# A change to a kernel

A Trainium2 kernel in Tile. Each change is traced through the code before it is run; then its result is given, and at the end why.

## The reference

~~~python
import numpy as np
import jax
import jax.numpy as jnp
def _softmax(x, axis=-1):
    return jax.nn.softmax(x, axis=axis)
def _gelu(x):
    return jax.nn.gelu(x, approximate=True)
def _silu(x):
    return jax.nn.silu(x)
def _sigmoid(x):
    return jax.nn.sigmoid(x)
def _layernorm(x, axis=-1, eps=1e-05):
    m = jnp.mean(x, axis=axis, keepdims=True)
    v = jnp.var(x, axis=axis, keepdims=True)
    return (x - m) / jnp.sqrt(v + eps)
def _scatter_add(tgt, idx, src, axis=0):
    return tgt.at[idx].add(src)
def _segment_sum(src, seg, n):
    return jax.ops.segment_sum(src, seg, n)
kernel_name = 'mk_cond_resid_d1_seqx_r2_4806c4'
def setup_inputs(seed: int=0):
    np.random.seed(seed)
    _w = jnp.asarray
    def _rec_inputs():
        import jax
        import jax.numpy as jnp
        _rk = jax.random.key(seed)
        x = 0.000341 + 1 * jax.random.normal(jax.random.fold_in(_rk, 1), (4, 1024, 512), jnp.float32)
        _lenS = 1024 - jax.random.randint(jax.random.fold_in(_rk, 7), (4,), 0, max(1, 1024 // 4) + 1, jnp.int32)
        _lenS2 = 1024 - jax.random.randint(jax.random.fold_in(_rk, 8), (4,), 0, max(1, 1024 // 4) + 1, jnp.int32)
        cond_512 = -0.003599 + 1.01223 * jax.random.normal(jax.random.fold_in(_rk, 11), (4, 256), jnp.float32)
        return (x, cond_512)
    x, cond_512 = _rec_inputs()
    def _L0_cond_setup():
        import jax, jax.numpy as jnp
        import numpy as np
        B, L, D = (8, 1024, 512)
        key = jax.random.key(seed)
        k0, k1, k2, k3 = jax.random.split(key, 4)
        hidden0 = jax.random.normal(k0, (B, D // 2), dtype=jnp.float32)
        hidden1 = jax.random.normal(k1, (B, D // 2), dtype=jnp.float32)
        x = jax.random.normal(k2, (B, L, D), dtype=jnp.float32)
        W = jax.random.normal(k3, (3 * D, D), dtype=jnp.float32) * (1.0 / np.sqrt(3 * D))
        b = jnp.zeros((D,), dtype=jnp.float32)
        return {'hidden0': hidden0, 'hidden1': hidden1, 'x': x, 'W': W, 'b': b}
    _L0_cond_all = _L0_cond_setup()
    _L0_cond_in = {k: v for k, v in _L0_cond_all.items() if k in ('W', 'b')}
    del _L0_cond_all
    return {'x': x, 'cond_512': cond_512, 'L0_cond_W': _L0_cond_in['W'], 'L0_cond_b': _L0_cond_in['b']}
def reference(x, cond_512, L0_cond_W, L0_cond_b):
    import jax
    import jax.numpy as jnp
    def _L0_cond_ref(hidden0, hidden1, x, W, b):
        import jax, jax.numpy as jnp
        import numpy as np
        B, L, D = (8, 1024, 512)
        hidden = jnp.concatenate([hidden0, hidden1], axis=-1)
        x_mean = jnp.mean(x, axis=1, keepdims=True)
        ones_L = jnp.ones((1, L, 1), dtype=x.dtype)
        fused = jnp.concatenate([x, x_mean * ones_L, hidden[:, None, :] * ones_L], axis=-1)
        relation = jax.nn.relu(jnp.einsum('bld,do->blo', fused, W) + b)
        return relation
    x = x + _L0_cond_ref(cond_512, cond_512, x, L0_cond_W, L0_cond_b)
    return x
_drawn_inputs = setup_inputs
def setup_inputs(seed=0):
    import zlib
    import numpy as np
    out = dict(_drawn_inputs(seed))
    spreads = {'L0_cond_b': (0.0, 0.1)}
    factors = {}
    for name, (base, spread) in spreads.items():
        noise = np.random.default_rng([zlib.crc32(name.encode()), seed]).standard_normal(out[name].shape)
        drawn = base * np.exp(spread * noise) if base else spread * noise
        out[name] = jnp.asarray(drawn.astype(out[name].dtype))
    for name, factor in factors.items():
        out[name] = (out[name] * factor).astype(out[name].dtype)
    return out
~~~

## The kernel

This version passes the check below.

~~~python
from contextlib import ExitStack
import concourse.bass as bass
import concourse.tile as tile
from concourse import mybir
from concourse.masks import make_identity
from concourse._compat import with_exitstack
F32 = mybir.dt.float32
F32R = mybir.dt.float32r
BF16 = mybir.dt.bfloat16
AF = mybir.ActivationFunctionType
ALU = mybir.AluOpType
AX = mybir.AxisListType
PSUM = bass.MemoryType.PSUM
N_WARM = 11
@with_exitstack
def kernel_body(
    ctx: ExitStack,
    tc: tile.TileContext,
    x: bass.AP,
    cond: bass.AP,
    W: bass.AP,
    b: bass.AP,
    out: bass.AP,
):
    nc = tc.nc
    B, L, D = x.shape
    H = cond.shape[1]
    P = 128
    Q = 32
    NQ = P // Q
    J = D // P
    KH = H // P
    T = 512
    NB = T // Q
    GR = L // T
    NG = B * GR
    HT = T // 2
    HB = NB // 2
    NZ = 6
    LEAD = 11
    const = ctx.enter_context(tc.tile_pool(name="const", bufs=1))
    zpool = ctx.enter_context(tc.tile_pool(name="zpool", bufs=NZ))
    spool = ctx.enter_context(tc.tile_pool(name="spool", bufs=J + LEAD))
    small = ctx.enter_context(tc.tile_pool(name="small", bufs=2))
    rpool = ctx.enter_context(tc.tile_pool(name="rpool", bufs=4))
    opool = ctx.enter_context(tc.tile_pool(name="opool", bufs=2))
    ps_o = ctx.enter_context(tc.tile_pool(name="ps_o", bufs=6, space=PSUM))
    ps_x = ctx.enter_context(tc.tile_pool(name="ps_x", bufs=2, space=PSUM))
    ctx.enter_context(tc.manual_schedule())
    xv = x.rearrange("r (g n t) (i d) -> (r g) i t n d", t=Q, n=NB, i=NQ)
    ov = out.rearrange("r (g n t) (i d) -> (r g) i t n d", t=Q, n=NB, i=NQ)
    Wv = W.rearrange("(s i j a) o -> s i a j o", i=NQ, j=J, a=Q)
    def quarter(i):
        return slice(i * Q, (i + 1) * Q)
    ident = const.tile([P, P], F32, name="ident")
    make_identity(nc, ident)
    zs = {}
    def load_x(g, n0=0, n1=NB, engines=(nc.sync,) * 4):
        if g not in zs:
            zs[g] = zpool.tile([P, NB, P], F32, tag="z", name=f"z{g}")
        for i in range(NQ):
            engines[i].dma_start(out=zs[g][quarter(i), n0:n1], in_=xv[g, i, :, n0:n1])
    def load_w(w, s, j0=0, j1=J, engines=(nc.sync,) * 4):
        for i in range(NQ):
            engines[i].dma_start(out=w[quarter(i), j0:j1], in_=Wv[s, i, :, j0:j1])
    both = (nc.sync, nc.sync, nc.scalar, nc.scalar)
    w_x = const.tile([P, J, D], F32, name="w_x")
    w_mean = const.tile([P, J, D], F32, name="w_mean")
    load_x(0, 0, HB, both)
    load_w(w_x, 0, 0, J // 2, both)
    load_w(w_x, 0, J // 2, J)
    c_sb = const.tile([B, H], F32, name="c_sb")
    nc.gpsimd.dma_start(out=c_sb, in_=cond)
    bT = const.tile([P, J], F32, name="bT")
    for i in range(NQ):
        nc.gpsimd.dma_start(
            out=bT[quarter(i)], in_=b.rearrange("(i j a) -> i a j", i=NQ, j=J)[i]
        )
    load_x(0, HB, NB)
    load_x(1)
    load_w(w_mean, 1)
    w_cond = const.tile([P, 2, KH * D], F32, name="w_cond")
    nc.sync.dma_start(
        out=w_cond.rearrange("p s (h o) -> p s h o", h=KH),
        in_=W[2 * D : 3 * D].rearrange("(s h p) o -> p s h o", p=P, h=KH),
    )
    for g in range(2, NZ):
        load_x(g)
    warm = const.tile([P, T], BF16, name="warm")
    nc.vector.memset(warm, 0.0)
    ones = const.tile([P, 1], F32, name="ones")
    nc.vector.memset(ones, 1.0)
    table_warm = const.tile([P, 1], F32, name="table_warm")
    nc.scalar.activation(table_warm, ones, AF.Relu)
    pw = ps_x.tile([P, T], F32, tag="aux", name="pw")
    pt = pw[:, : KH * B].rearrange("p (h b) -> p h b", h=KH)
    cT = const.tile([P, KH, B], F32, name="cT")
    def warm_up(n):
        for _ in range(n):
            nc.tensor.matmul(
                pw[:, KH * B :], lhsT=warm[:, :P], rhs=warm[:, KH * B :], start=True, stop=True
            )
    warm_up(N_WARM - 4)
    for h in range(KH):
        nc.tensor.matmul(
            pt[:, h, :], lhsT=c_sb[:, h * P : (h + 1) * P], rhs=ident[:B, :B],
            start=True, stop=True,
        )
    warm_up(4)
    quarters = const.tile([P, NQ, Q], F32, name="quarters")
    w_hi = const.tile([P, J, D], F32R, name="w_hi")
    w_lo = const.tile([P, J, D], F32R, name="w_lo")
    def given(t):
        return t.rearrange("p (i c a) -> p c i a", i=NQ, c=J)
    def reordered(t):
        return t.rearrange("p (c i a) -> p c i a", c=J, i=NQ)
    def split_w_hi(eng, j):
        out_, in_ = reordered(w_hi[:, j, :]), given(w_x[:, j, :])
        if eng is nc.scalar:
            eng.activation(out_, in_, AF.Copy)
        else:
            eng.tensor_copy(out_, in_)
    def split_w_lo(eng, j):
        eng.tensor_tensor(
            reordered(w_lo[:, j, :]),
            given(w_x[:, j, :]),
            reordered(w_hi[:, j, :].bitcast(F32)),
            ALU.subtract,
        )
    xT, hi, lo, sums = {}, {}, {}, {}
    NS = GR + 1
    def prep_tiles(g):
        r, s = divmod(g, GR)
        if s == 0:
            sums[r] = small.tile([P, J, NS], F32, tag="sums", name=f"sums{r}")
            if r:
                nc.gpsimd.memset(sums[r], 0.0)
        hi[g], lo[g] = [], []
    def turn(g, j, t0=0, t1=T):
        if not t0:
            if g > 1:
                xT[g, j] = ps_x.tile([P, T], F32, tag="aux", name=f"xT{g}_{j}")
            elif not j:
                first = opool.tile([P, J, T], F32, tag="o", name=f"xT{g}")
                for k in range(J):
                    xT[g, k] = first[:, k, :]
            hi[g].append(spool.tile([P, T], F32R, tag="hi", name=f"hi{g}_{j}"))
            lo[g].append(spool.tile([P, T], F32R, tag="lo", name=f"lo{g}_{j}"))
        nc.vector.transpose(
            xT[g, j][:, t0:t1].rearrange("p (n t) -> p n t", t=Q),
            zs[g][:, t0 // Q : t1 // Q, j * Q : (j + 1) * Q],
        )
    def split_hi(g, j, t0=0, t1=T):
        r, s = divmod(g, GR)
        if t0:
            s = NS - 1
        nc.scalar.activation(
            hi[g][j][:, t0:t1], xT[g, j][:, t0:t1], AF.Copy,
            accum_out=sums[r][:, j, s : s + 1],
        )
    def split_lo(g, j, t0=0, t1=T):
        nc.vector.tensor_tensor(
            lo[g][j][:, t0:t1], xT[g, j][:, t0:t1], hi[g][j][:, t0:t1].bitcast(F32),
            ALU.subtract,
        )
    wc = const.tile([P, KH * D], F32, name="wc")
    parts, totals = {}, {}
    def cond_weights(eng):
        eng.tensor_tensor(wc, w_cond[:, 0, :], w_cond[:, 1, :], ALU.add)
    def weigh_cond(r, eng):
        terms = small.tile([P, J + KH, D], F32, tag="terms", bufs=1, name=f"terms{r}")
        for k in range(KH):
            nc.scalar.activation(
                terms[:, J + k, :], wc[:, k * D : (k + 1) * D], AF.Copy,
                scale=cT[:, k, r : r + 1],
            )
        eng.tensor_tensor(terms[:, J, :], terms[:, J, :], terms[:, J + 1, :], ALU.add)
        parts[r] = terms
    def total(r):
        tot = small.tile([P, J], F32, tag="tot", name=f"tot{r}")
        nc.vector.tensor_reduce(tot, sums[r], AX.X, ALU.add)
        nc.vector.tensor_scalar(tot, tot, 1.0 / L, None, ALU.mult)
        totals[r] = tot
    def weigh_mean(r):
        for j in range(J):
            nc.scalar.activation(
                parts[r][:, j, :], w_mean[:, j, :], AF.Copy, scale=totals[r][:, j : j + 1]
            )
    def add_up(r, eng):
        t = parts[r]
        eng.tensor_tensor(t[:, 0:2, :], t[:, 0:2, :], t[:, 2:4, :], ALU.add)
        eng.tensor_tensor(t[:, 0, :], t[:, 0, :], t[:, 1, :], ALU.add)
        eng.tensor_tensor(t[:, 0, :], t[:, 0, :], t[:, J, :], ALU.add)
    def add_partitions(r):
        terms = parts[r]
        turned = terms[:, 1, :]
        nc.vector.transpose(turned, terms[:, 0, :])
        s = small.tile([P, D // Q], F32, tag="s", name=f"s{r}")
        nc.vector.tensor_reduce(s, turned.rearrange("p (k a) -> p k a", a=Q), AX.X, ALU.add)
        parts[r] = s
    biases = {}
    def bias_term(r):
        pb = ps_x.tile([P, NQ, J], F32, tag="aux", name=f"pb{r}")
        nc.tensor.matmul(
            pb.rearrange("p i c -> p (i c)"), lhsT=quarters.rearrange("p i a -> p (i a)"),
            rhs=parts.pop(r), start=True, stop=True,
        )
        t = small.tile([P, J], F32, tag="bias", name=f"bias{r}")
        for i in range(NQ):
            q = quarter(i)
            nc.vector.tensor_tensor(t[q], pb[q, i, :], bT[q], ALU.add)
        biases[r] = t
    def bank(g, c):
        return ps_o.tile([P, T], F32, tag="po", name=f"po{g}_{c}")
    def passes(g):
        return ((w_hi, hi[g]), (w_lo, hi[g]), (w_hi, lo[g]))
    def product(po, g, c, t0=0, t1=T):
        n = 0
        for w, v in passes(g):
            for j in range(J):
                nc.tensor.matmul(
                    po[:, t0:t1], lhsT=w[:, j, c * P : (c + 1) * P], rhs=v[j][:, t0:t1],
                    start=(n == 0), stop=(n == 3 * J - 1),
                )
                n += 1
    def product_in_order(pos, order, t0, t1):
        for n, (w, v, j) in enumerate(order):
            for c in range(J):
                nc.tensor.matmul(
                    pos[c][:, t0:t1], lhsT=w[:, j, c * P : (c + 1) * P], rhs=v[j][:, t0:t1],
                    start=(n == 0), stop=(n == len(order) - 1),
                )
    outs, ys = {}, {}
    def keep(g, c, po):
        y = rpool.tile([P, T], F32, tag="kept", name=f"kept{g}_{c}")
        nc.scalar.activation(y, po, AF.Copy)
        return y
    def relu(g, c, po, t0=0, t1=T):
        y = rpool.tile([P, T], F32, tag="y", name=f"y{g}_{c}_{t0}")
        nc.scalar.activation(
            y[:, t0:t1], po[:, t0:t1], AF.Relu, bias=biases[g // GR][:, c : c + 1]
        )
        ys[g, c, t0] = y
    def turn_back(g, c, t0=0, t1=T):
        if g not in outs:
            outs[g] = opool.tile([P, NB, P], F32, tag="o", name=f"o{g}")
        nc.vector.transpose(
            outs[g][:, t0 // Q : t1 // Q, c * Q : (c + 1) * Q],
            ys.pop((g, c, t0))[:, t0:t1].rearrange("p (n t) -> p n t", t=Q),
        )
    def add_x(eng, g, n0, n1, c=None):
        d = slice(0, P) if c is None else slice(c * Q, (c + 1) * Q)
        o = outs[g][:, n0:n1, d]
        eng.tensor_tensor(o, o, zs[g][:, n0:n1, d], ALU.add)
    def store(g, n0=0, n1=NB, engines=(nc.sync,) * 4):
        for i in range(NQ):
            engines[i].dma_start(out=ov[g, i, :, n0:n1], in_=outs[g][quarter(i), n0:n1])
    prep_tiles(0)
    prep_tiles(1)
    for j in range(J):
        turn(0, j, 0, HT)
        split_hi(0, j, 0, HT)
    split_w_hi(nc.vector, 0)
    split_w_hi(nc.scalar, 1)
    split_lo(0, 0, 0, HT)
    split_lo(0, 1, 0, HT)
    split_w_hi(nc.vector, 3)
    split_w_hi(nc.scalar, 2)
    split_lo(0, 2, 0, HT)
    split_lo(0, 3, 0, HT)
    for j in range(J):
        split_w_lo(nc.vector if j < J // 2 else nc.gpsimd, j)
    for j in range(J):
        turn(0, j, HT, T)
        split_hi(0, j, HT, T)
    for j in range(J):
        split_lo(0, j, HT, T)
    nc.vector.tensor_copy(cT, pt)
    pos = [bank(0, c) for c in range(J)]
    product_in_order(
        pos,
        [(w_hi, hi[0], 0), (w_hi, hi[0], 1), (w_hi, lo[0], 0), (w_hi, lo[0], 1)]
        + [(w_hi, hi[0], 3), (w_hi, hi[0], 2), (w_hi, lo[0], 3), (w_hi, lo[0], 2)]
        + [(w_lo, hi[0], j) for j in range(J)],
        0, HT,
    )
    for j in range(J):
        turn(1, j)
        split_hi(1, j)
    split_lo(1, 0)
    total(0)
    for j in range(1, J):
        split_lo(1, j)
    delta = small.tile([P, Q], F32, tag="delta", bufs=1, name="delta")
    nc.vector.tensor_reduce(
        delta, ident.rearrange("p (i a) -> p a i", i=NQ), AX.X, ALU.add
    )
    nc.vector.tensor_copy(quarters, delta.unsqueeze(1).to_broadcast([P, NQ, Q]))
    product_in_order(pos, [(w, v, j) for w, v in passes(0) for j in range(J)], HT, T)
    cond_weights(nc.vector)
    kept = [keep(0, c, pos[c]) for c in range(J)]
    weigh_cond(0, nc.vector)
    weigh_mean(0)
    add_up(0, nc.vector)
    add_partitions(0)
    waiting = [(0, c, kept[c]) for c in range(J)]
    in_sbuf = {(0, c) for c in range(J)}
    ready, turned = [], []
    todo = [(g, j) for g in range(2, NG) for j in range(J)]
    at = {}
    def split_turned(step):
        while turned:
            g, j = turned.pop(0)
            split_lo(g, j)
            if g % GR == GR - 1:
                r = g // GR
                if j == 0:
                    weigh_cond(r, nc.vector if r == 1 else nc.gpsimd)
                elif j == J - 1:
                    total(r)
                    at.setdefault(step + 1, []).append(lambda r=r: weigh_mean(r))
                    eng, n = (nc.vector, 0) if r == 1 else (nc.gpsimd, 3)
                    at.setdefault(step + 2, []).append(lambda r=r, eng=eng: add_up(r, eng))
                    at.setdefault(step + 2 + n, []).append(lambda r=r: add_partitions(r))
                    at.setdefault(step + 3 + n, []).append(lambda r=r: bias_term(r))
    def turn_back_ready():
        while ready:
            g, c = ready.pop(0)
            turn_back(g, c)
            if c == J - 1:
                add_x(nc.gpsimd, g, 0, HB)
                add_x(nc.gpsimd, g, HB, NB)
                store(g)
                if g + NZ < NG:
                    load_x(g + NZ)
    for g in range(1, NG - 1):
        for c in range(J):
            step = g * J + c
            po = bank(g, c)
            product(po, g, c)
            if step == 2 * J - 1:
                bias_term(0)
            for f in at.pop(step, []):
                f()
            fresh = []
            while waiting and waiting[0][0] // GR in biases and len(fresh) < 2:
                g1, c1, po1 = waiting.pop(0)
                relu(g1, c1, po1)
                fresh.append((g1, c1))
            new = 0
            while todo and new < 2 and todo[0][0] * J + todo[0][1] <= step + LEAD:
                g1, c1 = todo.pop(0)
                if c1 == 0:
                    prep_tiles(g1)
                turn(g1, c1)
                split_hi(g1, c1)
                split_turned(step)
                turned.append((g1, c1))
                new += 1
            if not new:
                split_turned(step)
            turn_back_ready()
            ready += fresh
            held = [n for n, (g1, c1, po1) in enumerate(waiting) if not (g1, c1) in in_sbuf]
            if len(held) > 4:
                g1, c1, po1 = waiting[held[0]]
                waiting[held[0]] = (g1, c1, keep(g1, c1, po1))
                in_sbuf.add((g1, c1))
            waiting.append((g, c, po))
    g = NG - 1
    for t0 in (0, HT):
        n0, n1 = t0 // Q, (t0 + HT) // Q
        for c in range(J):
            po = bank(g, c)
            product(po, g, c, t0, t0 + HT)
            turn_back_ready()
            for f in at.pop(g * J + c, []) if not t0 else []:
                f()
            while waiting:
                g1, c1, po1 = waiting.pop(0)
                relu(g1, c1, po1)
                ready.append((g1, c1))
            relu(g, c, po, t0, t0 + HT)
            turn_back(g, c, t0, t0 + HT)
            add_x(nc.vector if t0 and c == J - 1 else nc.gpsimd, g, n0, n1, c)
        store(g, n0, n1, (nc.sync, nc.sync, nc.sync, nc.gpsimd) if t0 else (nc.sync,) * 4)
_INS = ["x", "cond_512", "L0_cond_W", "L0_cond_b"]
_OUTS = [((4, 1024, 512), "float32")]
def kernel(**inputs):
    import numpy as _np
    import concourse.bacc as _bacc
    import concourse.tile as _tile
    from concourse import mybir as _mybir
    from concourse.bass_utils import run_bass_kernel_spmd as _run
    nc = _bacc.Bacc("TRN2", target_bir_lowering=False, num_devices=1)
    arrays, args = {}, []
    for name in _INS:
        a = _np.ascontiguousarray(inputs[name])
        arrays[f"in_{name}_dram"] = a
        args.append(nc.dram_tensor(f"in_{name}_dram", a.shape, _mybir.dt.from_np(a.dtype), kind="ExternalInput").ap())
    for i, (shape, dtype) in enumerate(_OUTS):
        dt = _mybir.dt.from_np(_np.dtype(dtype))
        args.append(nc.dram_tensor(f"out_{i}_dram", shape, dt, kind="ExternalOutput").ap())
    with _tile.TileContext(nc) as tc:
        kernel_body(tc, *args)
    r = _run(nc, [arrays], core_ids=[0])
    return r.results[0]["out_0_dram"]
~~~

## The check

Each version is built for the chip and then run in the instruction-level simulator with its race detector on. The run must end, and the outputs must be finite and agree with the reference within bounds. A version can fail by a data race, a semaphore race, a deadlock, NaN or inf, wrong values, a read of memory that it has not written, or a refusal by the build. The simulator fills memory that was never written with NaN and refuses most reads of bytes that still belong to an earlier tile. Tile gives a tile its slot at its first write; tiles of one tag take their slots in the order in which the code first writes them, while other ready work may be reordered; a deadlock over slots is found when the kernel is built. The race detector takes semaphore waits and drains, with what follows from them, as order. Queue order serves between TensorE's matmuls and transposes, except in the row-tile case below; on another engine it does not order a compute instruction's write after an earlier compute instruction's read, whatever the distance. It also counts as data races, when nothing orders them, two engines on one PSUM bank and 32-partition quadrant, reads included; two matmuls from different row tiles of one tiling mode into one bank and quadrant; and two Pool instructions in which different Q7 cores both read or both write the same 16 partitions, the cores being counted from each operand's start partition. A wait on an engine's compute instruction covers its earlier compute instructions. Most reads of SBUF or PSUM bytes last written under another tensor's name are refused, padding included.

## Change 1, to the kernel above

~~~diff
--- before.py
+++ after.py
@@ -167,14 +167,13 @@
     parts, totals = {}, {}
     def cond_weights(eng):
         eng.tensor_tensor(wc, w_cond[:, 0, :], w_cond[:, 1, :], ALU.add)
-    def weigh_cond(r, eng):
+    def weigh_cond(r):
         terms = small.tile([P, J + KH, D], F32, tag="terms", bufs=1, name=f"terms{r}")
         for k in range(KH):
             nc.scalar.activation(
                 terms[:, J + k, :], wc[:, k * D : (k + 1) * D], AF.Copy,
                 scale=cT[:, k, r : r + 1],
             )
-        eng.tensor_tensor(terms[:, J, :], terms[:, J, :], terms[:, J + 1, :], ALU.add)
         parts[r] = terms
     def total(r):
         tot = small.tile([P, J], F32, tag="tot", name=f"tot{r}")
@@ -190,7 +189,8 @@
         t = parts[r]
         eng.tensor_tensor(t[:, 0:2, :], t[:, 0:2, :], t[:, 2:4, :], ALU.add)
         eng.tensor_tensor(t[:, 0, :], t[:, 0, :], t[:, 1, :], ALU.add)
-        eng.tensor_tensor(t[:, 0, :], t[:, 0, :], t[:, J, :], ALU.add)
+        for k in range(KH):
+            eng.tensor_tensor(t[:, 0, :], t[:, 0, :], t[:, J + k, :], ALU.add)
     def add_partitions(r):
         terms = parts[r]
         turned = terms[:, 1, :]
@@ -297,32 +297,32 @@
     )
     nc.vector.tensor_copy(quarters, delta.unsqueeze(1).to_broadcast([P, NQ, Q]))
     product_in_order(pos, [(w, v, j) for w, v in passes(0) for j in range(J)], HT, T)
-    cond_weights(nc.vector)
     kept = [keep(0, c, pos[c]) for c in range(J)]
-    weigh_cond(0, nc.vector)
-    weigh_mean(0)
-    add_up(0, nc.vector)
-    add_partitions(0)
     waiting = [(0, c, kept[c]) for c in range(J)]
     in_sbuf = {(0, c) for c in range(J)}
     ready, turned = [], []
     todo = [(g, j) for g in range(2, NG) for j in range(J)]
-    at = {}
+    at = {
+        J: [lambda: cond_weights(nc.gpsimd)],
+        J + 1: [lambda: weigh_cond(0), lambda: weigh_mean(0)],
+        J + 2: [lambda: add_up(0, nc.vector), lambda: add_partitions(0)],
+        J + 3: [lambda: bias_term(0)],
+    }
     def split_turned(step):
         while turned:
             g, j = turned.pop(0)
             split_lo(g, j)
             if g % GR == GR - 1:
                 r = g // GR
-                if j == 0:
-                    weigh_cond(r, nc.vector if r == 1 else nc.gpsimd)
-                elif j == J - 1:
+                if j == J - 1:
                     total(r)
-                    at.setdefault(step + 1, []).append(lambda r=r: weigh_mean(r))
                     eng, n = (nc.vector, 0) if r == 1 else (nc.gpsimd, 3)
-                    at.setdefault(step + 2, []).append(lambda r=r, eng=eng: add_up(r, eng))
-                    at.setdefault(step + 2 + n, []).append(lambda r=r: add_partitions(r))
-                    at.setdefault(step + 3 + n, []).append(lambda r=r: bias_term(r))
+                    at.setdefault(step + 1, []).extend(
+                        [lambda: weigh_cond(r), lambda: weigh_mean(r)]
+                    )
+                    at.setdefault(step + 2, []).append(lambda: add_up(r, eng))
+                    at.setdefault(step + 2 + n, []).append(lambda: add_partitions(r))
+                    at.setdefault(step + 3 + n, []).append(lambda: bias_term(r))
     def turn_back_ready():
         while ready:
             g, c = ready.pop(0)
@@ -338,10 +338,6 @@
             step = g * J + c
             po = bank(g, c)
             product(po, g, c)
-            if step == 2 * J - 1:
-                bias_term(0)
-            for f in at.pop(step, []):
-                f()
             fresh = []
             while waiting and waiting[0][0] // GR in biases and len(fresh) < 2:
                 g1, c1, po1 = waiting.pop(0)
@@ -359,6 +355,8 @@
                 new += 1
             if not new:
                 split_turned(step)
+            for f in at.pop(step, []):
+                f()
             turn_back_ready()
             ready += fresh
             held = [n for n, (g1, c1, po1) in enumerate(waiting) if not (g1, c1) in in_sbuf]
~~~

### Trace

1. Hunks in order.
 - `weigh_cond(r)` loses its engine and its add of `terms[:, J]` and `terms[:, J+1]`; tag "terms" (1 slot).
 - `add_up` now adds `t[:, J + k, :]` for k = 0, 1 into `t[:, 0, :]`.
 - The preamble drops `cond_weights`, `weigh_cond(0)`, `weigh_mean(0)`, `add_up(0)` and `add_partitions(0)`. These and `bias_term(0)` move into `at` at steps 4 to 7; `cond_weights` moves to Pool.
 - `split_turned` registers `weigh_cond` together with `weigh_mean`; the lambdas lose their default arguments.
 - In the loop, the call of `at`'s functions moves from just after `product` to after the turns, hence after the `relu` loop. The special `bias_term(0)` goes.

2. Sum of terms. Old: (t0+t2)+(t1+t3)+(t4+t5). New: the same six terms, with t4 and t5 added one after the other. `t` has J+KH = 6 rows, so J+1 = 5 is in bounds. All operands are fp32 in SBUF, which Vector and Pool may both read. Only rounding differs.

3. Do the lambdas see a later `r` or `eng`? Each `split_turned` call has its own frame. In the loop `split_turned(step)` runs before each `turned.append`, so `turned` never holds more than one entry and each call sets `r` at most once. Those values are therefore fixed.

4. Who writes `wc`, `parts[0]` and `totals[0]` before they are read? `wc` is written at step 4 by Pool from `w_cond` (SBUF) and read at step 5. `total(0)` stays in the preamble. `weigh_cond(0)` sets `parts[0]` before `weigh_mean(0)` reads it. `quarters` and `cT` are written earlier. Tile tracks these dependencies and adds the semaphores.

5. Slot of "terms": terms0 is last read by `add_partitions(0)` at step 6. Next, when is each r handled? `todo` indices run 8..31, two per step up to step 10 (20, 21), then one per step (step + 11). Index 15 is turned at step 7 and split at step 8, so r=1 gets steps 9, 10, 10, 11. Index 23 is turned at step 12 and split at 13, so r=2 gets 14, 15, 18, 19. Index 31 is turned at step 20 and split at 21, so r=3 gets 22, 23, 26, 27. The terms tiles are thus written at steps 5, 9, 14 and 22, after the previous readers at 6, 10 and 18. No overlap.

6. Tag "aux" (2 slots): at step 7 `pb0` comes after `turn(3,3)`, with `split_lo(3,3)` still pending. `xT(3,2)` is already split, so `pb0` takes its slot; its adds follow at once and free that slot for `turn(4,0)`, after which `split_lo(3,3)` is issued. Slots come from a free pool, so the pending `xT(3,3)` does not block this.

7. PSUM "po" (6 slots) and "kept" (4), with biases arriving one round later.
 - Step 7: `relu` finds no bias for r=0; waiting becomes kept 0_0..0_3 and 1_0..1_3.
 - Step 8: relu 0_0 and 0_1; held is 4, no keep; then 2_0 is appended.
 - Step 9: relu 0_2 and 0_3; held is 5, so `keep(1,0)` takes a fifth "kept" tile, whose slot from 0_0 was read at step 8.
 - Step 10: relu 1_0, 1_1; live banks are 1_1..1_3, 2_0..2_2, six.
 - Step 11: relu 1_2, 1_3; `bank(2,3)` makes six again, 1_1 having been read.
 - From step 12 on the queue shrinks; at step 19 it holds 4_0..4_3.
 Neither tag is over its count.

8. Tag "y" (rpool, 4 slots) inside the loop: two `relu` per step, and `turn_back_ready()` consumes the previous step's two afterwards. At most four are live, so this closes in the main loop.

9. The tail. At step 27 (g=6, c=3) the `relu` loop is `while waiting and waiting[0][0] // GR in biases`. Group 6 has r=3, and `bias_term(3)` is in `at[27]`, which now runs after this loop. So `fresh` is empty at step 27. By step 24 all of group 5 has gone, and steps 25 and 26 released nothing either, so `ready` is empty. After step 27 `waiting` holds 6_0, 6_1, 6_2 and 6_3. Before the change the bias came ahead of the loop, 6_0 and 6_1 were released at step 27, and only two were left.

10. g=7, t0=0, c=0: `bank(7,0)` is the fifth live bank, which fits. `turn_back_ready()` finds nothing. `while waiting` issues `relu` for 6_0..6_3, four "y" tiles filling all four slots. Earlier y tiles were turned back by step 25. Then `relu(g, c, po, t0, t0 + HT)` writes a fifth "y" tile. Its slot must come from one of 6_0..6_3, whose only readers are `turn_back(6, c)`, and those stand in `ready` until the `turn_back_ready()` of c=1.

11. Could `turn_back(6,0)` be moved ahead? In code order, `turn_back(7,0)` follows `relu(7,0)` directly, on Vector, and comes before `turn_back(6,0)`. It also makes the first write of o7 under tag "o". `turn_back(6,0)` makes the first write of o6 under the same tag. Tiles of one tag are first written in code order, so o6 may not be written before o7. The chain: `relu(7,0)` needs a y slot, which needs some `turn_back(6,c)`; the first of those needs o7's first write in `turn_back(7,0)`, which reads the y of `relu(7,0)`. All four group-6 transposes write o6, so none escapes. `manual_schedule` argues for written order too. The cycle closes on any allowed order.

12. The remaining places: `totals[3]` is written at step 21 and read at 22; `add_up(3)` runs at step 23 and `add_partitions(3)` at 26. No other fault turned up.

13. Weighing: arithmetic, closures and the earlier slots hold. The certain fault is the circular wait for a fifth "y" slot at the start of the last group. A slot cycle is found when the kernel is built, so the forecast is a deadlock before any value is computed.

Verdict before the run: it deadlocks (chance of passing: 5 in 100).

### Result

The version deadlocked.

~~~text
DeadlockException: Deadlock detected!
Tile y7_0_0_1049 (needed by I-1050, InstActivation from kernel.py::240) is waiting for a slot of tag 'y' of pool 'rpool' (bufs=4); all of that tag's slots are held by y6_0_0_1041, y6_1_0_1043, y6_2_0_1045, y6_3_0_1047.
Tile po7_2_1154 (needed by I-1155, InstMatmult from kernel.py::221) is waiting for a slot of tag 'po' of pool 'ps_o' (bufs=6); all of that tag's slots are held by po7_0_1028, po7_0_1120, po7_1_1054, po7_1_1137, po7_2_1082, po7_3_1099.
If the tiles on a line above must be live at the same time, raise bufs= for their tag or give some of them another tag.
  line 402, in kernel: with _tile.TileContext(nc) as tc:
~~~

## Trying a fix

Steps 9 to 11 of the trace found this circular wait. y7_0_0_1049 is the fifth "y" tile; y6_0_0_1041, y6_1_0_1043, y6_2_0_1045 and y6_3_0_1047 fill bufs=4. po7_2_1154 waits behind it, since the six po7 banks need later group-7 relus.

~~~diff
--- before.py
+++ after.py
@@ -379,4 +379,5 @@
                 relu(g1, c1, po1)
                 ready.append((g1, c1))
+            turn_back_ready()
             relu(g, c, po, t0, t0 + HT)
             turn_back(g, c, t0, t0 + HT)
~~~

The four group-6 transposes now precede the fifth "y" write, so its slot comes free, and o6 is first written before o7. Earlier stores of o4 and o5 free both "o" slots, and the relus of group 6 release its PSUM banks. The call finds an empty list in later iterations. Tag counts stay unchanged. The remaining risk is a race or wrong value that the build deadlock hid; none appears in the recount. Chance of passing: 91 in 100.

The patched version passed the check.

The patched version passed, which confirms that the "y" wait is gone and that it hid no second fault the check finds; it was not run on a chip. The patch cures the fault and keeps all of change 1. Group 6's transposes give up their delay behind (7, 0). Running `bias_term(3)` ahead of the `relu` loop could also serve, untested. "need later group-7 relus" is false for po7_0_1028: the blocked `relu(7, 0)` itself reads it.

## Why change 1 failed

The deciding rule is stated with the check: tiles of one tag are first written in the order in which the code writes them. The next tile in a slot also has to wait for the readers of the tile that holds it. Before the change `bias_term(3)` ran ahead of the `relu` loop at step 27. The first `turn_back_ready()` of group 7 then turned 6_0 and 6_1 back, so o6 was written before o7 and at most three "y" tiles were live.

On a chip. The build stops while the instructions are being ordered, so no program exists and nothing reaches a chip.

The trace in hindsight. Steps 9 to 11 decided it, and they hold.

One statement of step 7 is false: "From step 12 on the queue shrinks". After steps 11 to 19 `waiting` holds 4, 3, 2, 1, 1, 1, 2, 3, 4 entries, so it grows again from step 17. The conclusion for the main loop is unharmed.

The trace did not foresee the `po` line, which follows from the blocked `relu`. The patched version's pass settles the questions about the closures, "terms" and "aux" for that version.

To carry over. When a bias or other release is moved behind the loop that tests for it, recount at the last trip how many tiles carry over, and check that the reader that frees a slot does not itself wait, for example through data, through the written order under `manual_schedule` or through the first-write order of another tag, for the tile that needs the slot.
